# A change to a kernel

A Trainium2 kernel in raw Bass. Each change is traced through the code before it is run; then its result is given, and at the end why.

## The kernel

This version passes the check below. Parts that the changes do not touch are left out, as marked.

~~~python
import concourse.bass as bass
from concourse import mybir
from contextlib import ExitStack
import numpy as np
_INS = ['x', 'ctx_768', 'mask_BxS2_bk0', 'L0_xattn_Wq', 'L0_xattn_bq', 'L0_xattn_Wk', 'L0_xattn_bk', 'L0_xattn_Wv',
        'L0_xattn_bv', 'L0_xattn_Wo', 'L0_xattn_bo', 'L0_ffn_W1', 'L0_ffn_b1', 'L0_ffn_W2', 'L0_ffn_b2',
        'L1_xattn_ln_x_g', 'L1_xattn_ln_x_b', 'L1_xattn_ln_l_g', 'L1_xattn_ln_l_b', 'L1_xattn_qn_g', 'L1_xattn_kn_g',
        'L1_xattn_Wq', 'L1_xattn_Wkv', 'L1_xattn_Wlkv', 'L1_xattn_Wo', 'L1_xattn_bo', 'L1_ffn_gate_w', 'L1_ffn_gate_b',
        'L1_ffn_w1', 'L1_ffn_b1', 'L1_ffn_w3', 'L1_ffn_b3', 'L1_ffn_w2', 'L1_ffn_b2', 'L1_ffn_sw1', 'L1_ffn_sb1',
        'L1_ffn_sw3', 'L1_ffn_sb3', 'L1_ffn_sw2', 'L1_ffn_sb2']
class Chain:
    def __init__(self, eng, sem):
        self.eng, self.sem, self.base, self.n, self.at, self.per = eng, sem, 0, 0, None, 0
    def loop(self, at, per):
        self.at, self.per, self.n = at, per, 0
    def done(self, turns):
        assert self.n == self.per, (self.n, self.per)
        self.base += turns * self.per
        self.at, self.n = None, 0
    def __call__(self, instruction):
        instruction.then_inc(self.sem, 1)
        self.n += 1
        if self.at is None:
            self.base, self.n = self.base + 1, 0
            self.eng.wait_ge(self.sem, self.base)
# ... lines 26 to 32 stand in the diff
    SK, DC = ins['ctx_768'].shape[1:]
    T = B * S // P
    TB = S // P
    KC = D // P
    SKB = B * SK
    HID = ins['L0_ffn_W1'].shape[0]
    HC = HID // P
    DH = ins['L1_xattn_qn_g'].shape[0]
    NH = D // DH
    QKV = 3 * D
    E = ins['L1_ffn_gate_w'].shape[0]
    I2 = ins['L1_ffn_w1'].shape[2]
    I = I2 // 2
    IC = I // P
# ... lines 47 to 49 left out
    DA = DH + 1
# ... lines 51 to 53 left out
    BIG = 1e30
    ALPHA, LIMIT = 1.702, 7.0
    WEXP = 2 * KC * I2 + IC * D
    OFF1, OFF3, OFF2 = 0, KC * I2, 2 * KC * I2
    SHARED = E
    SHARED_AT = E - 1
    NB = 2 * I2 + D
    ctx = ExitStack()
    with ctx:
        ctx.enter_context(nc.allow_non_contiguous_dma(reason="short bias columns"))
        def sb(name, shape, dt=f32):
            return ctx.enter_context(nc.sbuf_tensor(name, shape, dt))
        def sem(name):
            return ctx.enter_context(nc.semaphore(name))
        moe_in = nc.dram_tensor("moe_in", (SLOTS * P, D), f32, kind="Internal").ap()
        moe_x = nc.dram_tensor("moe_x", (T * P, D), f32, kind="Internal").ap()
# ... lines 70 to 75 stand in the diff
        class Words:
            def __init__(self, buf, at, end):
                self.buf, self.at, self.end = buf, at, end
            def take(self, n, parts=None, dt=None):
                a, words = self.at, n if dt is None else (n + 1) // 2
                self.at += words
                assert self.at <= self.end, (self.at, self.end)
                v = self.buf[:, a:a + words]
                if dt is not None:
                    v = v.bitcast(dt)
                return v if parts is None else v.rearrange("p (a b) -> p a b", a=parts)
        scr = Words(wexp, WEXP, SHARED_AT * WEXP)
        qkv = scr.take(T * QKV, T)
        mark = scr.at
        scr.at = WEXP
        w1_raw = scr.take(HC * D, HC)
        w2_raw = scr.take(KC * HID, KC)
        w1T = scr.take(KC * HID, KC, bf16)
        w2T = scr.take(HC * D, HC, bf16)
        b1_all = scr.take(HID)
        h_f = [scr.take(HID) for _ in range(2)]
        h_q = [scr.take(HID, dt=bf16) for _ in range(2)]
        h_qT = [scr.take(HID, HC, bf16) for _ in range(2)]
        assert scr.at <= mark
# ... lines 100 to 136 stand in the diff
        xq = [ax.take(D, dt=bf16) for _ in range(2)]
        xqT = [ax.take(D, KC, bf16) for _ in range(2)]
        p0 = ax.take(4 * SK, 4)
        ckv = ax.take(B * 2 * D, B)
        b2_all, bo1_all, gate_raw = ax.take(D), ax.take(D), ax.take(D)[0:E]
        ax.at = 0
        x_in = [ax.take(D) for _ in range(2)]
# ... lines 144 to 153 left out
        ident = sb("ident", [P, P])
        ident_b = sb("ident_b", [P, P], bf16)
        ones = sb("ones", [P, P])
        ones_b = sb("ones_b", [P, P], bf16)
        before = sb("before", [P, P], bf16)
        bias_b = sb("bias_b", [96, NB], bf16)
        hot_sh = sb("hot_sh", [96, P], bf16)
        sm = Words(small, 0, 800)
        stats = sm.take(T * 6, T)
        mv = sm.take((T + B) * 2, T + B)
        root_a, root_s, root_t, rstd = (sm.take(T * 2 * NH + 2 * NH) for _ in range(4))
# ... lines 165 to 167 left out
        gateb = sb("gateb", [P, E])
        cols = sm.take(40)
        bk0, bv0, bq0 = cols[:, 0:2], cols[:, 2:4], cols[:, 4:6]
        lg, lb, xg, xb = cols[:, 6:8], cols[:, 8:10], cols[:, 10:12], cols[:, 12:14]
        qg, kg = cols[:, 14:15], cols[:, 15:16]
        wsum, wsc, winv = cols[:, 16:18], cols[:, 18:20], cols[:, 20:22]
        amax, aden, arow = cols[:, 22:24], cols[:, 24:26], cols[:, 26:28]
# ... lines 175 to 189 stand in the diff
        score, biased, sel, cum, pos, row, tmp8 = (rt.take(T * E, T) for _ in range(7))
        big1, big2 = rt.take(T * E * E, T * E), rt.take(T * E * E, T * E)
        sel_b, cum_b, inc_b = (rt.take(T * E, T, bf16) for _ in range(3))
        lower = rt.take(E * E, E)
        cnt, cnt_i, ntile, tend, tstart = (rt.take(E) for _ in range(5))
# ... lines 195 to 202 left out
        slot_i = sb("slot_i", [1, SLOTS], i32)
        hot = sb("hot", [96, SLOTS], bf16)
        eno_i = sb("eno_i", [P, 1], i32)
        eno = sb("eno", [P, 1])
        names = """ld_x ld_l0 ld_ffn ld_l1 ld_route ld_shared ld_e0 ld_mid ld_last const prep_full prep_free
            root_in root_out chain chain_pool
# ... lines 209 to 215 stand in the diff
        s = {n: sem(n) for n in names}
        st_in = [sem(f"ym_in{u}") for u in range(2)]
        mnames = "xin xinT_full xinT prod lifted gated sigd lined hid hT_full hT y ysb hot yout".split()
        m = [{n: sem(f"m{k}_{n}") for n in mnames} for k in range(2)]
# ... lines 220 to 224 left out
        W = ins
# ... lines 226 to 231 left out
        def _(sp):
            def load(dst, src, to):
                sp.dma_start(dst, src).then_inc(s[to], 16)
                NLD[to] = NLD.get(to, 0) + 16
# ... lines 236 to 249 left out
            load(wq_raw[:], W['L1_xattn_Wq'].rearrange("(t p) n -> p t n", p=P), 'ld_l1')
            load(wlkv_raw[:], W['L1_xattn_Wlkv'].rearrange("(t p) n -> p t n", p=P), 'ld_l1')
            load(wkv_raw[:], W['L1_xattn_Wkv'].rearrange("(t p) n -> p t n", p=P), 'ld_l1')
            load(wo_raw[:], W['L1_xattn_Wo'].rearrange("(t p) n -> p t n", p=P), 'ld_l1')
            for dst, w in ((lg, 'L1_xattn_ln_l_g'), (lb, 'L1_xattn_ln_l_b')):
                load(dst, W[w].rearrange("(c p) -> p c", p=P), 'ld_l1')
            for dst, w in ((xg, 'L1_xattn_ln_x_g'), (xb, 'L1_xattn_ln_x_b')):
# ... lines 257 to 265 stand in the diff
            def expert(at, w1, w3, w2, to):
                base = at * WEXP
                for off, w, c in ((OFF1, w1, KC), (OFF3, w3, KC), (OFF2, w2, IC)):
                    n = w.shape[-1]
                    load(wexp[:, base + off:base + off + c * n].rearrange("p (c n) -> p c n", c=c),
                         w.rearrange("(c p) n -> p c n", p=P), to)
            expert(SHARED_AT, W['L1_ffn_sw1'], W['L1_ffn_sw3'], W['L1_ffn_sw2'], 'ld_shared')
            expert(0, W['L1_ffn_w1'][0], W['L1_ffn_w3'][0], W['L1_ffn_w2'][0], 'ld_e0')
            sp.wait_ge(s['const'], 1)
# ... lines 275 to 287 left out
            sp.wait_ge(s['a_oT'], 1)
# ... lines 289 to 296 left out
            def tiles(k, n, src, dst):
                def turn(t, u, first):
                    if not first:
                        sp.wait_ge(m[k]['xinT_full'], t - 1)
                    sp.dma_start(x_in[u], src[bass.ds(t * P, P), :]).then_inc(m_x[k][u], 16)
                def store(t, u):
                    sp.wait_ge(m[k]['ysb'], t + 1)
                    sp.dma_start(dst[bass.ds(t * P, P), :], y_sb[u]).then_inc(m_st[k][u], 16)
# ... lines 305 to 310 left out
                done = (n - 2) // 2 * 2
# ... lines 312 to 325 left out
            for t in range(T):
# ... lines 327 to 330 left out
                if t >= 1:
                    sp.wait_ge(c_used, t)
                    sp.dma_start(outv[:, t - 1, :], x_sb[:, t - 1, :]).then_inc(c_out, 16)
            sp.wait_ge(c_used, T)
            sp.dma_start(outv[:, T - 1, :], x_sb[:, T - 1, :]).then_inc(c_out, 16)
            sp.wait_ge(c_out, 16 * T)
        @block.gpsimd
        def _(pool):
            g = nc.gpsimd
            link = Chain(pool, s['chain_pool'])
            g.memset(zeros[:], 0.0).then_inc(s['const'], 1)
# ... lines 342 to 353 left out
            g.iota(eno_i[:], pattern=[[0, 1]], base=0, channel_multiplier=1).then_inc(s['const'], 1)
            with pool.Fori(0, T) as t:
                pool.wait_ge(s['f_xq'], t + 1)
                g.tensor_tensor(x_sb[:, bass.ds(t, 1), :].rearrange("p a d -> p (a d)"),
                                x_sb[:, bass.ds(t, 1), :].rearrange("p a d -> p (a d)"),
                                b2_all[:], ALU.add).then_inc(s['f_b2'], 1)
            with pool.Fori(0, T) as t:
                pool.wait_ge(s['l_xh'], t + 1)
                g.tensor_tensor(x_sb[:, bass.ds(t, 1), :].rearrange("p a d -> p (a d)"),
                                x_sb[:, bass.ds(t, 1), :].rearrange("p a d -> p (a d)"),
# ... lines 364 to 382 stand in the diff
                    pool.wait_ge(s['r_xT'], i * 2 + u)
                    g.tensor_copy(xn[:, u, :], xm[:, bass.ds(i * 2 + u, 1), :].rearrange("p a d -> p (a d)"))\
                        .then_inc(s['r_x'], 1)
            link(g.memset(lower[:], 1.0))
# ... lines 387 to 400 left out
            def pick(t, u):
                g.tensor_copy(hot_t[u][0:96, :], hot[:, bass.ds(t, 1)].to_broadcast([96, P])).then_inc(m[1]['hot'], 1)
# ... lines 403 to 422 left out
        def _(pe):
            mm = nc.tensor.matmul
            tr = nc.tensor.transpose
            unit = [0]
            def bank():
# ... lines 428 to 431 left out
            pe.wait_ge(s['const'], 2)
# ... lines 433 to 470 left out
            mm(o[:, 0:2], ones[:], wsum, start=True, stop=True).then_inc(s['prep_full'], 1)
# ... lines 472 to 485 left out
            pe.wait_ge(s['ld_l1'], NLD['ld_l1'])
# ... lines 487 to 526 left out
            G = 4
            with pe.Fori(0, B) as b:
                with pe.Fori(0, TB // G) as j:
                    it = b * (TB // G) + j
                    pe.wait_ge(s['g_xn'], it + 1)
# ... lines 532 to 535 left out
                    pe.wait_ge(s['g_xnT'], it + 1)
# ... lines 537 to 542 left out
                    pe.wait_ge(s['g_p'], it + 1)
# ... lines 544 to 546 left out
                    pe.wait_ge(s['g_pT'], it + 1)
# ... lines 548 to 604 left out
            with pe.Fori(0, (T - 4) // 2) as i:
                for u in range(2):
                    proj_in(i * 2 + (3 + u), 1 - u)
                    proj(i * 2 + (2 + u), u, False)
# ... lines 609 to 685 stand in the diff
                    pe.wait_ge(s['r_x'], t + 1)
                    for kc in range(KC):
                        last = tr(pb[u][:, kc * P:(kc + 1) * P], xn[:, u, kc * P:(kc + 1) * P], ident[:])
                    last.then_inc(s['r_xT_full'], 1)
                    pe.wait_ge(s['r_xT'], t + 1)
                    for kc in range(KC):
                        last = mm(pb[2][:, bass.ds(t * E, E)], xnT[:, kc, u * P:(u + 1) * P], gateT[:, kc, :],
# ... lines 693 to 699 stand in the diff
            def mixture(k, n, where, hot_of):
                def bring(t, u, turn):
                    pe.wait_ge(m_x[k][u], turn * 16 + 16)
                    pe.wait_ge(m[k]['xinT'], t)
                    for kc in range(KC):
                        last = tr(pb[4][:, kc * P:(kc + 1) * P], x_in[u][:, kc * P:(kc + 1) * P], ident[:])
# ... lines 706 to 719 left out
                def second(t, u, at):
# ... lines 721 to 724 left out
                    mm(pb[6][:, 0:D], hot_of(u), bias_b[:, 2 * I2:NB], start=False, stop=True).then_inc(m[k]['y'], 1)
                def step(t, u, turn, first, more):
                    at = where(t)
                    at_before = None if first else where(t, True)
                    pe.wait_ge(m[k]['xinT'], t + 1)
                    if k == 1:
                        pe.wait_ge(m[k]['hot'], t + 1)
                    pe.wait_ge(m[k]['gated'], t)
                    product(t, u, 0, at)
                    if not first:
                        hidden_T(t - 1)
                    pe.wait_ge(m[k]['lined'], t)
                    product(t, u, 1, at)
                    if not first:
                        second(t - 1, 1 - u, at_before)
                    if more:
                        bring(t + 1, 1 - u, turn)
# ... lines 742 to 762 left out
        def _(act):
# ... lines 764 to 770 left out
            with act.Fori(0, T // 4) as it:
                act.wait_ge(s['g_xnT_full'], it + 1)
                a(xnT[:, 0, :], pb[0][:], ACT.Copy)
                a(xnT[:, 1, :], pb[1][:], ACT.Copy).then_inc(s['g_xnT'], 1)
                act.wait_ge(s['g_sh'], it + 1)
# ... lines 776 to 778 left out
            def ffn_T(t, u):
                act.wait_ge(s['f_xqT_full'], t + 1)
                a(xqT[u][:].rearrange("p a b -> p (a b)"), pb[7][:].bitcast(bf16)[:, 0:D], ACT.Copy).then_inc(s['f_xqT'], 1)
# ... lines 782 to 784 left out
            def ffn_quant(t, u):
                act.wait_ge(s['f_hqT_full'], t + 1)
                a(h_qT[u][:].rearrange("p a b -> p (a b)"), pb[4 + u][:].bitcast(bf16), ACT.Copy).then_inc(s['f_hqT'], 1)
# ... lines 788 to 800 left out
            def proj_T(t, u, first):
# ... lines 802 to 804 left out
                for kc in range(KC):
                    last = a(xnT[:, kc, u * P:(u + 1) * P], pb[0][:, kc * P:(kc + 1) * P], ACT.Identity,
                             scale=lg[:, kc:kc + 1], bias=lb[:, kc:kc + 1])
                last.then_inc(s['l_xT'], 1)
            def proj_qk(t, u):
                act.wait_ge(s['l_qkv'], t + 1)
                act.wait_ge(s['const'], 2)
# ... lines 812 to 815 left out
            with act.Fori(0, (T - 2) // 2) as i:
                for u in range(2):
                    proj_qk(i * 2 + u, u)
                    proj_T(i * 2 + (2 + u), u, False)
# ... lines 820 to 853 stand in the diff
                    t = i * 2 + u
                    act.wait_ge(s['r_xT_full'], t + 1)
                    for kc in range(KC):
                        last = a(xnT[:, kc, u * P:(u + 1) * P], pb[u][:, kc * P:(kc + 1) * P], ACT.Copy)
                    last.then_inc(s['r_xT'], 1)
            act.wait_ge(s['r_e'], 1)
            a(score[:], score[:], ACT.Exp).then_inc(s['r_exp'], 1)
            def mixture(k, n):
                def tokens(t, u):
                    act.wait_ge(m[k]['xinT_full'], t + 1)
                    a(x_inT[u][:].rearrange("p a b -> p (a b)"), pb[4][:, 0:D], ACT.Copy).then_inc(m[k]['xinT'], 1)
                def lifted(t, side):
                    act.wait_ge(m[k]['prod'], t * 2 + (1 + side))
                    act.wait_ge(m[k]['lined' if side else 'gated'], t)
                    a(lift[side], pb[2 * side + 1][:], ACT.Copy).then_inc(m[k]['lifted'], 1)
                def hidden(t):
                    act.wait_ge(m[k]['hT_full'], t + 1)
                    a(h_moeT[:].rearrange("p a b -> p (a b)"), pb[5][:], ACT.Copy).then_inc(m[k]['hT'], 1)
                def result(t, u, turn):
                    act.wait_ge(m_st[k][u], turn * 16)
                    act.wait_ge(m[k]['y'], t + 1)
                    a(y_sb[u], pb[6][:, 0:D], ACT.Copy).then_inc(m[k]['ysb'], 1)
                def step(t, u, turn, first, more):
                    lifted(t, 0)
                    if not first:
                        hidden(t - 1)
                    act.wait_ge(m[k]['gated'], t + 1)
                    a(sig, gate, ACT.Sigmoid, scale=ALPHA).then_inc(m[k]['sigd'], 1)
                    lifted(t, 1)
                    if not first:
                        result(t - 1, 1 - u, turn)
                    if more:
                        tokens(t + 1, 1 - u)
# ... lines 887 to 899 left out
        def _(ve):
# ... lines 901 to 918 left out
            ve.wait_ge(s['const'], 2)
# ... lines 920 to 935 left out
            v.tensor_scalar(root_a[:, 0:T + B], mv[:, :, 1], LN_EPS, None, ALU.add).then_inc(s['root_in'], 1)
# ... lines 937 to 942 left out
            flat = lambda ap: ap.rearrange("p a b -> p (a b)")
# ... lines 944 to 960 left out
            v.tensor_reduce(wsum[:, 1:2], w2_raw[:], AX.XY, ALU.add, apply_absolute_value=True).then_inc(s['f_pre'], 1)
# ... lines 962 to 978 left out
            for kc in range(KC):
                o = filled()
                free(v.tensor_copy(wT[:, kc, D:QKV], o[:]))
            for kc, n in ((0, P), (1, DCR)):
                o = filled()
                free(v.tensor_copy(wcT[0:n, kc, :], o[0:n, :]))
            for hp in range(NH // 2):
                o = filled()
# ... lines 987 to 993 stand in the diff
            free(v.tensor_scalar(ctxT[0:DCR, 1, :], o[0:DCR, SKB:2 * SKB], xg[0:DCR, 1:2], xb[0:DCR, 1:2], ALU.mult, ALU.add))
            for b in range(B):
                o = filled()
                free(v.tensor_copy(ckv[0:SK, b, :], o[0:SK, :]))
            ve.wait_ge(s['prep_free'], units[0])
            def tile(t):
                return x_sb[:, bass.ds(t, 1), :].rearrange("p a d -> p (a d)")
            def col(ap, t):
# ... lines 1002 to 1007 left out
            with ve.Fori(0, T // 4) as it:
# ... lines 1009 to 1012 left out
                ve.wait_ge(s['g_sc'], it + 1)
                sc = pb[2][:, 0:4 * SK].rearrange("p (a b) -> p a b", a=4)
                link(v.tensor_reduce(mx4, sc, AX.X, ALU.max))
                v.tensor_tensor(p0[:], sc, mx4.unsqueeze(2).to_broadcast([P, 4, SK]), ALU.subtract).then_inc(s['g_sh'], 1)
                ve.wait_ge(s['g_p'], it + 1)
                link(v.tensor_reduce(sums4, p0[:], AX.X, ALU.add))
                link(v.reciprocal(sums4, sums4))
                ve.wait_ge(s['g_pT_full'], it + 1)
                v.tensor_copy(p0T[0:SK, :], pb[3][0:SK, :]).then_inc(s['g_pT'], 1)
                ve.wait_ge(s['g_av'], it + 1)
# ... lines 1023 to 1031 left out
            v.tensor_scalar(root_a[:, 0:T], mv[:, 0:T, 1], LN_EPS, None, ALU.add).then_inc(s['root_in'], 1)
            norm(T, 0.0)
            def ffn_quantise(t, u):
# ... lines 1035 to 1041 left out
                v.tensor_scalar(xq[u][:], xn[:, u, :], MAGIC, QB, ALU.subtract, ALU.min).then_inc(s['f_xq'], 1)
# ... lines 1043 to 1048 left out
            def ffn_requantise(t, u):
# ... lines 1050 to 1056 left out
                v.tensor_scalar(h_q[u], h_f[u], MAGIC, QB, ALU.subtract, ALU.min).then_inc(s['f_hq'], 1)
# ... lines 1058 to 1088 left out
            v.tensor_scalar(root_a[:, 0:T], root_t[:, 0:T], LN_EPS, None, ALU.add).then_inc(s['root_in'], 1)
# ... lines 1090 to 1094 left out
            def proj_kept(t, u):
                ve.wait_ge(s['l_qkv'], t + 1)
                v.tensor_copy(qkv[:, bass.ds(t, 1), 2 * D:QKV].rearrange("p a d -> p (a d)"), pb[2 + 2 * u][:, 0:D]).then_inc(s['l_v'], 1)
# ... lines 1098 to 1117 left out
            link.done((T - 2) // 2)
            proj_kept(T - 2, 0)
            proj_kept(T - 1, 1)
            link(v.tensor_copy(mx4[:, 0:1], hden[:, 0:1]))
            v.tensor_scalar(root_a[:, 0:NSS], ss_l[:, 0:NSS], 1.0 / DH, None, ALU.mult).then_inc(s['root_in'], 1)
# ... lines 1123 to 1164 stand in the diff
                link.loop(t, 1)
                link(statistics(t))
            link.done(T)
            aggregate()
            v.tensor_scalar(root_a[:, 0:T], mv[:, 0:T, 1], LN_EPS, None, ALU.add).then_inc(s['root_in'], 1)
            norm(T, 0.0)
            ve.wait_ge(s['zero'], 16 * SLOTS)
            with ve.Fori(0, T) as t:
                normalise(xm[:, bass.ds(t, 1), :].rearrange("p a d -> p (a d)"), t).then_inc(s['r_norm'], 1)
# ... lines 1174 to 1177 left out
            v.tensor_tensor(score[:], lg3, wide(den16), ALU.subtract).then_inc(s['r_e'], 1)
# ... lines 1179 to 1200 left out
            v.tensor_tensor(cum_b[:], cum[:], sel[:], ALU.subtract).then_inc(s['r_sel'], 1)
# ... lines 1202 to 1227 left out
            v.tensor_copy(hot_sh[:], eno[0:96, 0:1].to_broadcast([96, P])).then_inc(s['r_hot'], 1)
# ... lines 1229 to 1236 left out
            def mixture(k, n):
                def step(t):
                    ve.wait_ge(m[k]['lifted'], t * 2 + 1)
                    ve.wait_ge(m[k]['hid'], t)
                    link(v.tensor_tensor(gate, pb[0][:], lift[0], ALU.mult))
                    v.tensor_scalar(gate, gate, LIMIT, None, ALU.min).then_inc(m[k]['gated'], 1)
                    ve.wait_ge(m[k]['lifted'], t * 2 + 2)
                    link(v.tensor_tensor(line, pb[2][:], lift[1], ALU.mult))
                    v.tensor_scalar(line, line, LIMIT, -LIMIT, ALU.min, ALU.max).then_inc(m[k]['lined'], 1)
                    ve.wait_ge(m[k]['sigd'], t + 1)
                    link(v.tensor_tensor(sig, sig, gate, ALU.mult))
                    ve.wait_ge(m[k]['hT_full'], t)
                    v.scalar_tensor_tensor(h_moe, line, 1.0, sig, ALU.add, ALU.mult).then_inc(m[k]['hid'], 1)
# ... lines 1250 to 1255 left out
            for t in range(T):
# ... lines 1257 to 1261 left out
                v.tensor_tensor(x_sb[:, t, :], ya[u], ys[u], ALU.add).then_inc(c_used, 1)
# ... lines 1263 to 1277 left out
~~~

## The check

Each version is built for the chip and then run in the instruction-level simulator with its race detector on. The run must end, and the outputs must be finite and agree with the reference within bounds. A version can fail by a data race, a semaphore race, a deadlock, NaN or inf, wrong values, a read of memory that it has not written, or a refusal by the build. The simulator fills memory that was never written with NaN and refuses most reads of bytes that still belong to an earlier tile. The race detector takes semaphore waits and drains, with what follows from them, as order. Queue order serves between TensorE's matmuls and transposes, except in the row-tile case below; on another engine it does not order a compute instruction's write after an earlier compute instruction's read, whatever the distance. It also counts as data races, when nothing orders them, two engines on one PSUM bank and 32-partition quadrant, reads included; two matmuls from different row tiles of one tiling mode into one bank and quadrant; and two Pool instructions in which different Q7 cores both read or both write the same 16 partitions, the cores being counted from each operand's start partition. A wait on an engine's compute instruction covers its earlier compute instructions. Most reads of SBUF or PSUM bytes last written under another tensor's name are refused, padding included.

## Change 1, to the kernel above

~~~diff
--- before.py
+++ after.py
@@ -26,7 +26,7 @@
         else:
             self.eng.wait_ge(self.sem, self.at * self.per + (self.base + self.n))
 def program(nc, ins, out):
-    f32, bf16, i32 = mybir.dt.float32, mybir.dt.bfloat16, mybir.dt.int32
+    f32, bf16, i32, f32r = mybir.dt.float32, mybir.dt.bfloat16, mybir.dt.int32, mybir.dt.float32r
     ALU, ACT, AX = mybir.AluOpType, mybir.ActivationFunctionType, mybir.AxisListType
     P = 128
     B, S, D = ins['x'].shape
@@ -70,6 +70,16 @@
         moe_out = nc.dram_tensor("moe_out", (SLOTS * P, D), f32, kind="Internal").ap()
         moe_sh = nc.dram_tensor("moe_sh", (T * P, D), f32, kind="Internal").ap()
         x_sb = sb("x_sb", [P, T, D])
+        KW = -(-(S + SK) // 8) * 8
+        SPLIT = B * 4 * KW
+        early = ExitStack()
+        early.enter_context(nc.sbuf_tensor("early_rest", [P, SHARED_AT * WEXP - SPLIT], f32))
+        split = lambda name: [early.enter_context(nc.sbuf_tensor(f"{name}{u}", [P, KW], f32r)) for u in range(B)]
+        q_hi = split("q_hi")
+        q_lo = split("q_lo")
+        k_hl = split("k_hl")
+        k_hi = split("k_hi")
+        early.close()
         wexp = sb("wexp", [P, E * WEXP])
         aux = sb("aux", [P, 5250])
         small = sb("small", [P, 800])
@@ -100,37 +110,36 @@
         w1_t = h_f[0].bitcast(bf16).rearrange("p (a b) -> p a b", a=HC)
         w2_t = h_f[1].bitcast(bf16).rearrange("p (a b) -> p a b", a=KC)
         scr.at = mark
-        wT = scr.take(KC * QKV, KC)
-        wcT = scr.take(KC * 2 * D, KC)
         woT = scr.take(NH * (D + 1), NH)
         zeros = scr.take(D)
         mask_u = scr.take(SKB).bitcast(i32)
         first = scr.at
-        QT = [scr.take(S) for _ in range(2)]
-        KT = [scr.take(S + SK) for _ in range(2)]
-        vh = [scr.take((TB + 1) * DA, TB + 1) for _ in range(2)]
-        pT = [scr.take(512) for _ in range(3)]
-        oT = [scr.take(S) for _ in range(2)]
-        qs = [scr.take(TB * DH, TB) for _ in range(2)]
-        ks = [scr.take((TB + 1) * DH, TB + 1) for _ in range(2)]
-        ax = Words(wexp, first, scr.at)
-        l0_wq = ax.take(KC * D, KC)
-        l0_wk = ax.take(2 * D, 2)
-        l0_wv = ax.take(2 * D, 2)
-        l0_wo = ax.take(KC * D, KC)
-        l0_wqT = ax.take(KC * D, KC)
-        ctx_sb = ax.take(B * DC, B)
-        ctxT = ax.take(2 * SKB, 2)
-        kT0 = ax.take(KC * SKB, KC)
-        vT0 = ax.take(KC * SKB, KC)
-        m0 = ax.take(KC * SKB, KC)
-        c0 = ax.take(SKB)
-        vv0 = ax.take(B * D, B)
-        bo0 = ax.take(D)
+        wT = scr.take(KC * QKV, KC)
+        wcT = scr.take(KC * 2 * D, KC)
+        l0_wq = scr.take(KC * D, KC)
+        l0_wk = scr.take(2 * D, 2)
+        l0_wv = scr.take(2 * D, 2)
+        l0_wo = scr.take(KC * D, KC)
+        l0_wqT = scr.take(KC * D, KC)
+        ctx_sb = scr.take(B * DC, B)
+        ctxT = scr.take(2 * SKB, 2)
+        kT0 = scr.take(KC * SKB, KC)
+        vT0 = scr.take(KC * SKB, KC)
+        m0 = scr.take(KC * SKB, KC)
+        c0 = scr.take(SKB)
+        vv0 = scr.take(B * D, B)
+        bo0 = scr.take(D)
         wq_raw = scr.take(KC * D, KC)
         wlkv_raw = scr.take(2 * KC * D, 2 * KC)
         wkv_raw = scr.take(2 * KC * DC, 2 * KC)
         wo_raw = scr.take(KC * D, KC)
+        scr.at = first
+        q_dup = scr.take(TB * P, TB)
+        k_dup = scr.take((TB + 1) * P, TB + 1)
+        vh = [scr.take((TB + 1) * DA, TB + 1) for _ in range(2)]
+        pT = [scr.take(512) for _ in range(3)]
+        oT = [scr.take(S) for _ in range(2)]
+        assert scr.at <= SHARED_AT * WEXP - SPLIT
         ax = Words(aux, 0, 5250)
         xn = ax.take(4 * D, 4)
         xnT = ax.take(KC * 512, KC)
@@ -175,15 +184,14 @@
         hmax, hden, hrow = cols[:, 28:30], cols[:, 30:32], cols[:, 32:34]
         yden = cols[:, 34:36]
         maskc_u = sb("maskc_u", [SK, B], i32)
-        mask_row = sb("mask_row", [P, B, SK])
+        mask_row = sb("mask_row", [1, SKB], bf16)
         mask_col = sb("mask_col", [SK, B])
-        mask_now = sb("mask_now", [SK, 1])
         mx4, sums4 = sm.take(4), sm.take(4)
-        mx3 = sm.take(TB * 3, TB)
+        mx8 = sm.take(TB)
         negm = sm.take(TB)
         p0T = xnT[:, 0, :]
-        cmask = p0[:, 0, :]
-        pb = [ctx.enter_context(nc.psum_tensor(f"bank{n}", [P, 512], f32)) for n in range(8)]
+        banks = ctx.enter_context(nc.psum_tensor("banks", [P, 8 * 512], f32))
+        pb = [banks[:, n * 512:(n + 1) * 512] for n in range(8)]
         rt = Words(wexp, SHARED_AT * WEXP - 7200, SHARED_AT * WEXP)
         NORM_AT = 4
         xm = wexp[:, NORM_AT * WEXP:NORM_AT * WEXP + T * D].rearrange("p (a b) -> p a b", a=T)
@@ -209,7 +217,7 @@
             g_xn g_xnT_full g_xnT g_sc g_sh g_p g_pT_full g_pT g_av
             f_xq f_xqT_full f_xqT f_acc f_pre f_h f_amax f_h127 f_hq f_hqT_full f_hqT f_y f_yout f_b2
             l_xh l_xT_full l_xT l_qkv l_qk l_v l_sq l_ss l_bo
-            a_qk a_v t_full t_free a_mx_full a_mx_free a_negm a_rows a_s_full a_p a_pv a_o a_oT
+            a_qk a_v a_hi a_khi t_full t_free a_mx_full a_mx_free a_negm a_s_full a_p a_pv a_o a_oT
             r_norm r_x r_xT_full r_xT r_logit r_e r_exp r_sel r_pos r_done r_slot r_hot r_bias
             zero xdram scat
             """.split()
@@ -257,9 +265,10 @@
                 load(dst[:, 0:1], W[w][0:P].rearrange("(p a) -> p a", a=1), 'ld_l1')
                 load(dst[0:DCR, 1:2], W[w][P:DC].rearrange("(p a) -> p a", a=1), 'ld_l1')
             for dst, w in ((qg, 'L1_xattn_qn_g'), (kg, 'L1_xattn_kn_g')):
-                load(dst[0:DH], W[w].rearrange("(p a) -> p a", a=1), 'ld_l1')
+                for r in range(0, P, DH):
+                    load(dst[r:r + DH], W[w].rearrange("(p a) -> p a", a=1), 'ld_l1')
             load(bo1_all[:], W['L1_xattn_bo'].partition_broadcast(P), 'ld_l1')
-            load(mask_u, W['mask_BxS2_bk0'].rearrange("b k -> (b k)").partition_broadcast(P), 'ld_l1')
+            load(mask_u[0:1, :], W['mask_BxS2_bk0'].rearrange("b k -> (b k)").rearrange("(a n) -> a n", a=1), 'ld_l1')
             load(maskc_u[:], W['mask_BxS2_bk0'].rearrange("b k -> k b"), 'ld_l1')
             load(gate_raw[:], W['L1_ffn_gate_w'], 'ld_l1')
             load(gateb[:], W['L1_ffn_gate_b'].partition_broadcast(P), 'ld_l1')
@@ -364,19 +373,23 @@
                                 bo1_all[:], ALU.add).then_inc(s['l_bo'], 1)
             pool.wait_ge(s['l_bo'], T)
             for u in range(2):
-                link(g.memset(KT[u][DH:DA, :], 1.0))
+                link(g.memset(k_hl[u][:, S + SK:KW].bitcast(f32), 0.0))
+                link(g.memset(k_hi[u][DH:DA, 0:S + SK].bitcast(f32), 1.0))
                 link(g.memset(vh[u][:, :, DH:DA], 1.0))
-            with pool.Fori(0, B) as b:
-                with pool.Fori(0, NH // 2) as hp:
-                    it = b * (NH // 2) + hp
-                    for u in range(2):
-                        pool.wait_ge(s['a_o'], it * 2)
-                        col = hp * (2 * DH) + (2 * D + u * DH)
-                        g.tensor_copy(vh[u][:, 0:TB, 0:DH], qkv[:, bass.ds(b * TB, TB), bass.ds(col, DH)])
-                        colc = hp * (2 * DH) + (D + u * DH)
-                        g.tensor_copy(vh[u][0:SK, TB, 0:DH],
-                                      ckv[0:SK, bass.ds(b, 1), bass.ds(colc, DH)].rearrange("p a d -> p (a d)"))\
-                            .then_inc(s['a_v'], 1)
+            def head(n, h, b):
+                if n is not None:
+                    pool.wait_ge(s['a_o'], n - 1)
+                col = h * DH + 2 * D
+                g.tensor_copy(vh[b][:, 0:TB, 0:DH], qkv[:, b * TB:(b + 1) * TB, bass.ds(col, DH)])
+                g.tensor_copy(vh[b][0:SK, TB, 0:DH], ckv[0:SK, b, bass.ds(h * DH + D, DH)]).then_inc(s['a_v'], 1)
+                pool.wait_ge(s['a_hi'], 5 if n is None and b == 0 else 10 if n is None else n * 5 + 5)
+                pool.wait_ge(s['const'], 2)
+                g.tensor_copy(k_hi[b][0:DH, 0:S + SK], k_hl[b][0:DH, 0:S + SK]).then_inc(s['a_khi'], 1)
+            head(None, 0, 0)
+            head(None, 0, 1)
+            with pool.Fori(0, NH - 1) as i:
+                for b in range(B):
+                    head(i * 2 + (2 + b), i + 1, b)
             pool.wait_ge(s['r_norm'], T)
             with pool.Fori(0, T // 2) as i:
                 for u in range(2):
@@ -609,77 +622,99 @@
             proj_in(T - 1, 1)
             proj(T - 2, 0, False)
             proj(T - 1, 1, False)
-            USES = 15
             TP = pb[7]
             KTILES = [(c * P, P) for c in range(TB)] + [(S, SK)]
-            with pe.Fori(0, B) as b:
-                with pe.Fori(0, NH // 2) as hp:
-                    it = b * (NH // 2) + hp
-                    for u in range(2):
-                        n = it * 2 + u
-                        use = [0]
-                        def claim():
-                            pe.wait_ge(s['t_free'], n * USES + use[0])
-                            use[0] += 1
-                        pe.wait_ge(s['a_qk'], n + 1)
-                        for half in range(2):
-                            claim()
-                            for j in range(4):
-                                last = mm(TP[0:DH, j * P:(j + 1) * P], qs[u][:, half * 4 + j, :], ident[:], start=True, stop=True)
-                            last.then_inc(s['t_full'], 1)
-                        for half in range(2):
-                            claim()
-                            for j in range(4):
-                                last = mm(TP[0:DH, j * P:(j + 1) * P], ks[u][:, half * 4 + j, :], ident[:], start=True, stop=True)
-                            last.then_inc(s['t_full'], 1)
-                        claim()
-                        mm(TP[0:DH, 0:SK], ks[u][0:SK, TB, :], ident[0:SK, 0:SK], start=True, stop=True).then_inc(s['t_full'], 1)
-                        pe.wait_ge(s['t_free'], n * USES + 5)
-                        for t in range(TB):
-                            for k, (a, w) in enumerate(((0, 512), (512, 512), (S, SK))):
-                                if t == 0:
-                                    pe.wait_ge(s['a_mx_free'], n * (3 * TB))
-                                else:
-                                    pe.wait_ge(s['a_mx_free'], n * (3 * TB) + (3 * t - 2 + k))
-                                mm(pb[k][:, 0:w], QT[u][0:DH, t * P:(t + 1) * P], KT[u][0:DH, a:a + w], start=True, stop=True)\
-                                    .then_inc(s['a_mx_full'], 1)
-                        pe.wait_ge(s['a_negm'], n + 1)
-                        for half in range(2):
-                            claim()
-                            for j in range(4):
-                                t = half * 4 + j
-                                last = mm(TP[DH:DA, j * P:(j + 1) * P], negm[:, t:t + 1], ident[:], start=True, stop=True)
-                            last.then_inc(s['t_full'], 1)
-                        pe.wait_ge(s['t_free'], n * USES + 7)
-                        pe.wait_ge(s['a_v'], n + 1)
-                        NU = 2 * len(KTILES)
-                        def scores(q):
-                            c, half = divmod(q, 2)
-                            a, w = KTILES[c]
-                            if q >= 2:
-                                pe.wait_ge(s['a_p'], n * NU + (q - 1))
-                            mm(pb[3 + q % 2][0:w, :], KT[u][0:DA, a:a + w], QT[u][0:DA, half * 512:(half + 1) * 512],
-                               start=True, stop=True).then_inc(s['a_s_full'], 1)
-                        def values(q):
-                            c, half = divmod(q, 2)
-                            a, w = KTILES[c]
-                            pe.wait_ge(s['a_p'], n * NU + (q + 1))
-                            mm(pb[5 + half][0:DA, :], vh[u][0:w, c, :], pT[q % 3][0:w, :], start=c == 0,
-                               stop=c == len(KTILES) - 1).then_inc(s['a_pv'], 1)
-                        scores(0)
-                        for q in range(NU):
-                            if q + 1 < NU:
-                                scores(q + 1)
-                            if q == 0:
-                                pe.wait_ge(s['a_o'], n)
-                            values(q)
-                        pe.wait_ge(s['a_o'], n + 1)
-                        for t in range(TB):
-                            claim()
-                            mm(TP[:, 0:D + 1], oT[u][0:DA, t * P:(t + 1) * P],
-                               woT[0:DA, bass.ds(hp * 2 + u, 1), :].rearrange("p a d -> p (a d)"), start=True, stop=True)\
-                                .then_inc(s['t_full'], 1)
-                        assert use[0] == USES
+            NU = 2 * len(KTILES)
+            flat = lambda v: v.rearrange("p a b -> p (a b)")
+            def claim(use):
+                if not isinstance(use, int) or use > 0:
+                    pe.wait_ge(s['t_free'], use)
+            def turned(n, use, b, k):
+                if k == 0:
+                    pe.wait_ge(s['a_qk'], n + 1)
+                claim(use + k)
+                if k < 4:
+                    src = q_dup if k < 2 else k_dup
+                    for j in range(4):
+                        last = tr(TP[:, j * P:(j + 1) * P], src[:, (k % 2) * 4 + j, :], ident[:])
+                else:
+                    last = tr(TP[:, 0:SK], k_dup[0:SK, TB, :], ident[0:SK, 0:SK])
+                last.then_inc(s['t_full'], 1)
+            def maxima(n, use, b, t):
+                if t == 0:
+                    pe.wait_ge(s['t_free'], use + 5)
+                if t > 0 or not isinstance(n, int) or n > 0:
+                    pe.wait_ge(s['a_mx_free'], n * TB + t)
+                for a, w in ((0, 512), (512, 512), (S, SK + SK % 2)):
+                    mm(banks[:, a:a + w], q_hi[b][:, t * P:(t + 1) * P], k_hl[b][:, a:a + w], start=True, stop=a < S)
+                mm(banks[:, S:S + SK], ones_b[0:1, :], mask_row[0:1, b * SK:(b + 1) * SK], start=False, stop=True)\
+                    .then_inc(s['a_mx_full'], 1)
+            def minus(n, use, half):
+                if half == 0:
+                    pe.wait_ge(s['a_negm'], n + 1)
+                claim(use + half)
+                for j in range(4):
+                    last = mm(TP[DH:DA, j * P:(j + 1) * P], negm[:, half * 4 + j:half * 4 + j + 1], ident[:], start=True, stop=True)
+                last.then_inc(s['t_full'], 1)
+            def scores(n, b, q):
+                c, half = divmod(q, 2)
+                a, w = KTILES[c]
+                if q >= 2 or not isinstance(n, int) or n > 0:
+                    pe.wait_ge(s['a_p'], n * NU + (q - 1))
+                cols = slice(half * 512, (half + 1) * 512)
+                mm(pb[3 + q % 2][0:w, :], k_hl[b][:, a:a + w], q_hi[b][:, cols], start=True, stop=False)
+                mm(pb[3 + q % 2][0:w, :], k_hi[b][0:DA, a:a + w], q_lo[b][0:DA, cols], start=False, stop=True)\
+                    .then_inc(s['a_s_full'], 1)
+            def values(n, b, q):
+                c, half = divmod(q, 2)
+                a, w = KTILES[c]
+                pe.wait_ge(s['a_p'], n * NU + (q + 1))
+                mm(pb[5 + half][0:DA, :], vh[b][0:w, c, :], pT[q % 3][0:w, :], start=c == 0,
+                   stop=c == len(KTILES) - 1).then_inc(s['a_pv'], 1)
+            def joined(n, h, use, b, t):
+                if t == 0:
+                    pe.wait_ge(s['a_o'], n + 1)
+                claim(use + t)
+                mm(TP[:, 0:D + 1], oT[b][0:DA, t * P:(t + 1) * P], flat(woT[0:DA, bass.ds(h, 1), :]), start=True, stop=True)\
+                    .then_inc(s['t_full'], 1)
+            def step(n, b, h_last, use, first, last):
+                pe.wait_ge(s['t_free'], use)
+                pe.wait_ge(s['a_khi'], n + 1)
+                pe.wait_ge(s['a_v'], n + 1)
+                out_at = use if last else use + 5
+                minus_at = use + 5 if first else use + 5 + TB
+                scores(n, b, 0)
+                for q in range(NU):
+                    if q + 1 < NU:
+                        scores(n, b, q + 1)
+                    if q == 0 and not first:
+                        pe.wait_ge(s['a_o'], n)
+                    values(n, b, q)
+                    if q < 5 and not last:
+                        turned(n + 1, use, 1 - b, q)
+                    if 5 <= q < 5 + TB:
+                        if not last:
+                            maxima(n + 1, use, 1 - b, q - 5)
+                        if not first:
+                            joined(n - 1, h_last, out_at, 1 - b, q - 5)
+                    if q in (15, 16) and not last:
+                        minus(n + 1, minus_at, q - 15)
+            HEADS = B * NH
+            USES = 5 + TB + 2
+            for k in range(5):
+                turned(0, 0, 0, k)
+            for t in range(TB):
+                maxima(0, 0, 0, t)
+            for half in range(2):
+                minus(0, 5, half)
+            step(0, 0, 0, 7, True, False)
+            with pe.Fori(0, NH - 1) as i:
+                step(i * 2 + 1, 1, i, i * (2 * USES) + (USES - 1), False, False)
+                step(i * 2 + 2, 0, i, i * (2 * USES) + (2 * USES - 1), False, False)
+            end = (HEADS - 1) * USES - 1
+            step(HEADS - 1, 1, NH - 1, end, False, True)
+            for t in range(TB):
+                joined(HEADS - 1, NH - 1, end + TB, 1, t)
             with pe.Fori(0, T // 2) as i:
                 for u in range(2):
                     t = i * 2 + u
@@ -693,7 +728,6 @@
                                   start=kc == 0, stop=kc == KC - 1)
                     last.then_inc(s['r_logit'], 1)
             pe.wait_ge(s['r_sel'], 1)
-            flat = lambda v: v.rearrange("p a b -> p (a b)")
             mm(pb[0][:, 0:T * E], before[:], flat(sel_b), start=True, stop=False)
             mm(pb[0][:, 0:T * E], ones_b[:], flat(cum_b), start=False, stop=True)
             mm(pb[1][:, 0:E], ones_b[:], inc_b[:, T - 1, :], start=True, stop=True).then_inc(s['r_pos'], 1)
@@ -820,34 +854,43 @@
             proj_qk(T - 2, 0)
             proj_qk(T - 1, 1)
             root(T * 2 * NH + 2 * NH)
-            USES, NU = 15, 2 * (TB + 1)
-            with act.Fori(0, B) as b:
-                with act.Fori(0, NH // 2) as hp:
-                    it = b * (NH // 2) + hp
-                    for u in range(2):
-                        n = it * 2 + u
-                        dsts = [(QT[u][0:DH, 0:512], qg), (QT[u][0:DH, 512:S], qg), (KT[u][0:DH, 0:512], kg),
-                                (KT[u][0:DH, 512:S], kg), (KT[u][0:DH, S:S + SK], kg)]
-                        for k, (dst, gam) in enumerate(dsts):
-                            act.wait_ge(s['t_full'], n * USES + (k + 1))
-                            a(dst, pb[7][0:DH, 0:dst.shape[-1]], ACT.Copy, scale=gam[0:DH, :]).then_inc(s['t_free'], 1)
-                        for half in range(2):
-                            act.wait_ge(s['t_full'], n * USES + (6 + half))
-                            a(QT[u][DH:DA, half * 512:(half + 1) * 512], pb[7][DH:DA, :], ACT.Copy).then_inc(s['t_free'], 1)
-                        for q in range(NU):
-                            act.wait_ge(s['a_s_full'], n * NU + (q + 1))
-                            if q >= 3:
-                                act.wait_ge(s['a_pv'], n * NU + (q - 2))
-                            else:
-                                act.wait_ge(s['a_pv'], n * NU)
-                            if q < 2 * TB:
-                                a(pT[q % 3], pb[3 + q % 2][:], ACT.Exp).then_inc(s['a_p'], 1)
-                            else:
-                                a(pT[q % 3][0:SK, :], pb[3 + q % 2][0:SK, :], ACT.Exp, bias=mask_now[:])\
-                                    .then_inc(s['a_p'], 1)
-                        act.wait_ge(s['a_pv'], n * NU + NU)
-                        a(oT[u][0:DA, 0:512], pb[5][0:DA, :], ACT.Copy)
-                        a(oT[u][0:DA, 512:S], pb[6][0:DA, :], ACT.Copy).then_inc(s['a_o'], 1)
+            NU = 2 * (TB + 1)
+            HEADS, USES = B * NH, 5 + TB + 2
+            def high(n, use, b, k):
+                act.wait_ge(s['t_full'], use + (k + 1))
+                act.wait_ge(s['const'], 2)
+                dst, gam = ((q_hi[b][:, (k % 2) * 512:(k % 2 + 1) * 512], qg) if k < 2 else
+                            (k_hl[b][:, (k - 2) * 512:min((k - 1) * 512, S + SK)], kg))
+                a(dst, pb[7][:, 0:dst.shape[-1]], ACT.Copy, scale=gam[:, :]).then_inc(s['a_hi'], 1)
+            def minus(use, b, half):
+                act.wait_ge(s['t_full'], use + (half + 1))
+                a(q_lo[b][DH:DA, half * 512:(half + 1) * 512], pb[7][DH:DA, :], ACT.Copy).then_inc(s['t_free'], 1)
+            def step(n, b, use, first, last):
+                minus_at = use + 5 if first else use + 5 + TB
+                for q in range(NU):
+                    act.wait_ge(s['a_s_full'], n * NU + (q + 1))
+                    if q >= 3 or not first:
+                        act.wait_ge(s['a_pv'], n * NU + (q - 2))
+                    if q < 2 * TB:
+                        a(pT[q % 3], pb[3 + q % 2][:], ACT.Exp).then_inc(s['a_p'], 1)
+                    else:
+                        a(pT[q % 3][0:SK, :], pb[3 + q % 2][0:SK, :], ACT.Exp, bias=mask_col[:, b:b + 1]).then_inc(s['a_p'], 1)
+                    if 1 <= q <= 5 and not last:
+                        high(n + 1, use, 1 - b, q - 1)
+                    if q in (16, 17) and not last:
+                        minus(minus_at, 1 - b, q - 16)
+                act.wait_ge(s['a_pv'], n * NU + NU)
+                a(oT[b][0:DA, 0:512], pb[5][0:DA, :], ACT.Copy)
+                a(oT[b][0:DA, 512:S], pb[6][0:DA, :], ACT.Copy).then_inc(s['a_o'], 1)
+            for k in range(5):
+                high(0, 0, 0, k)
+            for half in range(2):
+                minus(5, 0, half)
+            step(0, 0, 7, True, False)
+            with act.Fori(0, NH - 1) as i:
+                step(i * 2 + 1, 1, i * (2 * USES) + (USES - 1), False, False)
+                step(i * 2 + 2, 0, i * (2 * USES) + (2 * USES - 1), False, False)
+            step(HEADS - 1, 1, (HEADS - 1) * USES - 1, False, True)
             root(T)
             with act.Fori(0, T // 2) as i:
                 for u in range(2):
@@ -987,7 +1030,7 @@
                 free(v.tensor_copy(woT[0:DH, 2 * hp:2 * hp + 2, 0:D], o[0:DH, :].rearrange("p (a b) -> p a b", a=2)))
             o = filled()
             free(v.tensor_copy(flat(gateT[:]), o[:, 0:KC * E]))
-            v.tensor_scalar(flat(mask_row[:]), mask_u, BIG, -BIG, ALU.mult, ALU.add)
+            v.tensor_scalar(mask_row[:], mask_u[0:1, :], BIG, -BIG, ALU.mult, ALU.add)
             v.tensor_scalar(mask_col[:], maskc_u[:], BIG, -BIG, ALU.mult, ALU.add).then_inc(s['f_pre'], 1)
             o = filled()
             v.tensor_scalar(ctxT[:, 0, :], o[:, 0:SKB], xg[:, 0:1], xb[:, 0:1], ALU.mult, ALU.add)
@@ -1123,42 +1166,72 @@
             norm(NSS, RMS_EPS)
             rq = rstd[:, 0:T * 2 * NH].rearrange("p (a b) -> p a b", a=T)
             link(v.tensor_scalar(rq[:, :, 0:NH], rq[:, :, 0:NH], float(DH) ** -0.5, None, ALU.mult))
-            USES = 15
+            HEADS, USES = B * NH, 5 + TB + 2
             ve.wait_ge(s['l_bo'], T)
-            with ve.Fori(0, B) as b:
-                with ve.Fori(0, NH // 2) as hp:
-                    it = b * (NH // 2) + hp
-                    link.loop(it, 2 * (TB + 1 + TB))
-                    for u in range(2):
-                        n = it * 2 + u
-                        h = hp * 2 + u
-                        for dst, a0, r0 in ((qs[u][:], 0, 0), (ks[u][:, 0:TB, :], D, NH)):
-                            src = qkv[:, bass.ds(b * TB, TB), bass.ds(hp * (2 * DH) + (a0 + u * DH), DH)]
-                            r = rq[:, bass.ds(b * TB, TB), bass.ds(hp * 2 + (r0 + u), 1)]
-                            v.tensor_tensor(dst, src, r.to_broadcast([P, TB, DH]), ALU.mult)
-                        v.tensor_copy(mask_now[:], mask_col[:, bass.ds(b, 1)])
-                        rc = rstd[0:SK, bass.ds(b * NH + hp * 2 + (T * 2 * NH + u), 1)]
-                        csrc = ckv[0:SK, bass.ds(b, 1), bass.ds(hp * (2 * DH) + u * DH, DH)].rearrange("p a d -> p (a d)")
-                        v.tensor_scalar(ks[u][0:SK, TB, :], csrc, rc, None, ALU.mult).then_inc(s['a_qk'], 1)
-                        for t in range(TB):
-                            for k in range(2):
-                                ve.wait_ge(s['a_mx_full'], n * (3 * TB) + (3 * t + k + 1))
-                                v.tensor_reduce(mx3[:, t, k:k + 1], pb[k][:], AX.X, ALU.max).then_inc(s['a_mx_free'], 1)
-                            ve.wait_ge(s['a_mx_full'], n * (3 * TB) + (3 * t + 3))
-                            v.tensor_tensor(cmask, pb[2][:, 0:SK], mask_row[:, bass.ds(b, 1), :].rearrange("p a d -> p (a d)"), ALU.add)\
-                                .then_inc(s['a_mx_free'], 1)
-                            ve.wait_ge(s['a_mx_free'], n * (3 * TB) + (3 * t + 3))
-                            link(v.tensor_reduce(mx3[:, t, 2:3], cmask, AX.X, ALU.max))
-                        v.tensor_reduce(negm, mx3[:], AX.X, ALU.max, negate=True).then_inc(s['a_negm'], 1)
-                        for t in range(TB):
-                            ve.wait_ge(s['t_full'], n * USES + (8 + t))
-                            link(v.reciprocal(yden[:, 0:1], pb[7][:, D:D + 1]))
-                            row_t = b * TB + t
-                            v.scalar_tensor_tensor(tile(row_t), pb[7][:, 0:D], yden[:, 0:1], tile(row_t), ALU.mult, ALU.add)\
-                                .then_inc(s['t_free'], 1)
-                        ve.wait_ge(s['t_free'], n * USES + USES)
-                        link(v.tensor_copy(yden[:, 1:2], yden[:, 0:1]))
-            link.done(B * NH // 2)
+            def scaled(h, b):
+                for dst, a0, r0 in ((q_dup, 0, 0), (k_dup[:, 0:TB, :], D, NH)):
+                    src = qkv[:, b * TB:(b + 1) * TB, bass.ds(h * DH + a0, DH)].unsqueeze(2).to_broadcast([P, TB, 2, DH])
+                    r = rq[:, b * TB:(b + 1) * TB, bass.ds(h + r0, 1)].unsqueeze(2).to_broadcast([P, TB, 2, DH])
+                    v.tensor_tensor(dst.rearrange("p t (a d) -> p t a d", a=2), src, r, ALU.mult)
+                rc = rstd[0:SK, bass.ds(h + (b * NH + T * 2 * NH), 1)]
+                csrc = ckv[0:SK, b, bass.ds(h * DH, DH)].unsqueeze(1).to_broadcast([SK, 2, DH])
+                v.tensor_scalar(k_dup[0:SK, TB, :].rearrange("p (a d) -> p a d", a=2), csrc, rc, None, ALU.mult)\
+                    .then_inc(s['a_qk'], 1)
+            def low(n, b, k):
+                ve.wait_ge(s['a_hi'], n * 5 + (k + 1))
+                if k < 2:
+                    hi, dst, src, gam = q_hi[b][0:DH], q_lo[b][0:DH], pb[7][0:DH], qg[0:DH, :]
+                else:
+                    hi, dst, src, gam = k_hl[b][DH:P], k_hl[b][DH:P], pb[7][DH:P], kg[DH:P, :]
+                at = slice((k % 2) * 512, (k % 2 + 1) * 512) if k < 4 else slice(S, S + SK)
+                v.scalar_tensor_tensor(dst[:, at], src[:, 0:at.stop - at.start], gam, hi[:, at].bitcast(f32), ALU.mult, ALU.subtract)\
+                    .then_inc(s['t_free'], 1)
+            def maximum(n, t):
+                ve.wait_ge(s['a_mx_full'], n * TB + (t + 1))
+                v.tensor_reduce(mx8[:, t:t + 1], banks[:, 0:S + SK], AX.X, ALU.max).then_inc(s['a_mx_free'], 1)
+            def minus(n):
+                ve.wait_ge(s['a_mx_free'], n * TB + TB)
+                v.tensor_scalar(negm, mx8, -1.0, None, ALU.mult).then_inc(s['a_negm'], 1)
+            def joined(use, b, t):
+                ve.wait_ge(s['t_full'], use + (t + 1))
+                link(v.reciprocal(yden[:, 0:1], pb[7][:, D:D + 1]))
+                x_t = x_sb[:, b * TB + t, :]
+                v.scalar_tensor_tensor(x_t, pb[7][:, 0:D], yden[:, 0:1], x_t, ALU.mult, ALU.add).then_inc(s['t_free'], 1)
+            def step(n, b, use, h_next, first, last, more):
+                if not last:
+                    for k in range(5):
+                        low(n + 1, 1 - b, k)
+                for t in range(TB):
+                    if not last:
+                        maximum(n + 1, t)
+                    if not first:
+                        joined(use if last else use + 5, 1 - b, t)
+                if not last:
+                    minus(n + 1)
+                if more:
+                    scaled(h_next, b)
+            scaled(0, 0)
+            for k in range(5):
+                low(0, 0, k)
+            ve.wait_ge(s['t_free'], 5)
+            scaled(0, 1)
+            for t in range(TB):
+                maximum(0, t)
+            minus(0)
+            step(0, 0, 7, 1, True, False, True)
+            with ve.Fori(0, NH - 2) as i:
+                link.loop(i, 2 * TB)
+                step(i * 2 + 1, 1, i * (2 * USES) + (USES - 1), i + 1, False, False, True)
+                step(i * 2 + 2, 0, i * (2 * USES) + (2 * USES - 1), i + 2, False, False, True)
+            link.done(NH - 2)
+            end = (HEADS - 3) * USES - 1
+            step(HEADS - 3, 1, end, NH - 1, False, False, True)
+            step(HEADS - 2, 0, end + USES, None, False, False, False)
+            end += 2 * USES
+            step(HEADS - 1, 1, end, None, False, True, False)
+            for t in range(TB):
+                joined(end + TB, 1, t)
+            ve.wait_ge(s['t_free'], end + 2 * TB)
             v.tensor_copy(mx4[:, 0:1], yden[:, 0:1]).then_inc(s['a_oT'], 1)
             ve.wait_ge(s['a_oT'], 1)
             with ve.Fori(0, T) as t:
~~~

### Trace

1. The diff, hunk by hunk.
- Header: adds `f32r`.
- Allocation: `early_rest` plus `q_hi`, `q_lo`, `k_hl`, `k_hi` (two each, [128, KW] f32r), closed before `wexp`, so they share its bytes up to `SHARED_AT * WEXP`.
- Scratch: `wT`, `wcT` and the layer-0 buffers move to `first`; `q_dup`, `k_dup`, `vh`, `pT`, `oT` overlay them.
- Small: `mask_row` becomes [1, SKB] bf16, `mx8` replaces `mx3`, and one PSUM tensor `banks` is sliced into `pb`.
- Semaphores: adds `a_hi`, `a_khi`.
- SP: `qg`, `kg` are replicated over 128 partitions, and the mask is loaded to row 0.
- Pool: pad and ones memsets, then `head` per head (`a_v`, `a_khi`).
- PE: heads are pipelined through `turned`, `maxima`, `minus`, `scores`, `values`, `joined` on banks 0-7.
- ACT: `high`, `minus`, the exponentials, `oT`.
- DVE: `scaled`, `low`, `maximum`, `minus`, `joined`.

2. Shapes. `maxima`'s loop and the half slices use 512 twice, so S = 1024, TB = 8, NU = 18, USES = 15. DH = 64 fits the duplicated `q_dup` rows. B = 2 by the static list of heads. The bank widths fit D = 256, NH = 4, HEADS = 8. SK is not printed as a number. `SK + SK % 2` and the memset of `S + SK:KW` only have a purpose for an odd SK, because an even SK reads no pad column.

3. Do the overlaid scratch buffers collide with live readers? Offsets from `first`: `q_dup` 0-1024, `k_dup` 1024-2176, `vh` 2176-3346. The old `wT` is 0-1536 and `wcT` 1536-2560. Pool's `vh` memset therefore meets `wcT`, not `wT`. `wcT` serves the context product whose result DVE copies to `ckv` in preparation, before any `l_xh`. Pool's `pool.wait_ge(s['l_bo'], T)` follows all `l_xh`, so that closes. `q_dup` and `k_dup` meet `wT`, but DVE writes them only after `proj_kept(T - 1, 1)` waited for the last `l_qkv`, so PE has finished reading.

4. Do the bank-7 use numbers agree? Prologue: turns 0-4, minus 5-6. Step 0 has use 7: turns 7-11, minus 12-13, 14 in all. Loop i = 0: step 1 use 14, turns 14-18, joined 19-26, minus 27-28, reaching 29 = 2 * USES - 1. Step 2 starts at 29 and ends at 44 = 30 + 14. Middle trip i = 1 starts at 44. After i = 2 the value is 104 = 7 * 15 - 1. The last step joins at 104-111, the tail at 112-119. DVE waits for `end + 2 * TB` = 120. The three engines agree.

5. Can the interleaving stop? At q = 4 PE needs `t_free` from `low(3)`, which follows ACT's `high(3)` after exponential 4; PE's `values(4)` precedes that claim and needs the same exponential. At q = 5 `maxima` waits for `low(4)`, fed by `high(4)` after exponential 5, whose scores were issued at q = 4. At q = 16 PE issued `scores(17)` before it claims the second minus, and ACT's first minus follows exponential 16. No cycle is found.

6. Ring reuse. `pT[q % 3]` waits for `a_pv` at `n * NU + (q - 2)`, the value product of q - 3; 18 is a multiple of 3, so it also holds across heads. Score banks 3 and 4 at a new head wait for `n * NU - 1` and `n * NU`, their last exponentials. Banks 5 and 6 wait for `a_o` = n. Banks 0-2 wait for `a_mx_free` = n * 8 + t. `oT`, `q_dup`, `negm` and `yden` are each rewritten behind a PE signal posted after their reads. These are ordered.

7. Are the arithmetic and operands right? `q_hi` holds the high part twice over 128 rows. `k_hl` is high in rows 0-63 and the remainder in 64-127. `q_lo` times `k_hi` adds the cross term, and row 64 adds minus the maximum. The mask is added by a bf16 product onto bank 2, and its masked keys also carry the exponential's bias. `low` takes one PSUM tensor and one SBUF tensor, with scalar and tensor in the same quadrant. The DVE reduction over 1024 + SK columns spans three banks; the Trainium skill's advanced-details page says one instruction may read several banks.

8. Who writes every byte that `maxima` reads? Its third product is `k_hl[b][:, a:a + w]` with `(S, SK + SK % 2)`. For SK = 77, as an example of an odd size, that is columns 1024 to 1101 inclusive. ACT's `high` for k = 4 writes up to `S + SK`, that is to column 1100. DVE's `low` writes the same columns. Column 1101 has a single writer under this name: Pool's `link(g.memset(k_hl[u][:, S + SK:KW].bitcast(f32), 0.0))`.

9. What orders PE's first read after that memset? PE runs `turned(0, 0, 0, k)`, then `maxima(0, 0, 0, t)`. Before t = 0 PE has waited for `a_qk` >= 1 and `t_free` >= 5. `a_qk` comes from DVE's `scaled`, behind `ve.wait_ge(s['l_bo'], T)`. `t_free` 1-5 come from `low`, behind ACT's `a_hi`. ACT waits for `t_full` and `const` >= 2.
The latest Pool events reachable on this path are the T increments of `l_bo`, and the memset comes after Pool's own wait for them. `const` is signalled at the start of the kernel. The memset increments only `chain_pool`, on which Pool itself waits. The first Pool signals after it are `a_v` and `a_khi`.

10. Does PE take one of those early enough? `pe.wait_ge(s['a_khi'], n + 1)` and the `a_v` wait stand in `step`. `step(0, 0, 0, 7, True, False)` comes after all eight `maxima(0, ...)` and both `minus` calls. So the read of `k_hl[0]`'s pad column by head 0 has no order with Pool's write. The opposite direction is open too: Pool waits for nothing from these products before that memset. The pad's product lands in bank 2 beyond the reduced columns, so values would likely stay right, yet the two SBUF accesses remain unordered.

11. Is the second buffer affected? Head 1's `maxima` runs inside `step(0)`, after `a_v` >= 1. Pool posts `a_v` only after every linked memset of the `for u in range(2)` loop, both buffers included. `k_hl[1]` is ordered, and so are later reads of `k_hl[0]`. The ones row of `k_hi` and the ones column of `vh` are first read in `step`, after the same waits. The hole is head 0 only.

12. Remaining places. Pool's `k_hi` copy waits for `a_hi` = 5, 10, then n * 5 + 5, and for `a_o` = n - 1, covering the older scores. It reads rows 0-63 while DVE writes rows 64-127. `a_oT` follows the last `t_free`, so SP's expert loads and the `xm` and `rt` writes come after PE's reads of the shared bytes.

13. Weighing. The semaphore counts, rings and split arithmetic hold. The one fault found is the pad column of `k_hl[0]`, read by PE in head 0's `maxima` with no path from Pool's memset. It rests on SK being odd, which the rounding expression strongly suggests. A race detector based on waits should report it whenever the memset runs before the read, however far apart the two are. A builder objection to the aliased f32r tensors is possible, but nothing printed supports one. The forecast is a data race.

Verdict before the run: it fails with a data race (chance of passing: 12 in 100).

### Result

The version failed with a data race.

~~~text
RaceCondition: Single-core race (core 0)
READ(k_hl0) without proper synchronization with prior op WRITE(k_hl0) which is Pool instruction #50, but this READ is only synchronized with Pool instructions through #49.
Prior Instruction I-415 :  PL Memset wait:S[l_bo]>=16 out=[dt.float32@k_hl0_set+1101:[[1104, 128], [1, 3]]] mode=Const constant=0  update:S[chain_pool]++1
Current Instruction I-1228 :  PE Matmult out=[dt.float32@banks_set+1024:[[4096, 128], [1, 78]]] in=[dt.float32r@k_hl0_set+1024:[[1104, 128], [1, 78]], dt.float32r@q_hi0_set:[[1104, 128], [1, 128]]] start_tensor_calc=True stop_tensor_calc=False tile_size=(128, 128) tile_position=(0, 0) 
~~~

## Trying a fix

Steps 8 to 10 found this. The WRITE is Pool's pad memset of `k_hl0` (+1101, 3 columns, Pool #50); the READ is head 0's third `maxima` product, 78 columns from +1024. The first `a_v` follows every linked memset of the `for u in range(2)` loop and needs no maxima, so waiting for it before those products supplies the missing order.

~~~diff
--- before.py
+++ after.py
@@ -704,4 +704,5 @@
             for k in range(5):
                 turned(0, 0, 0, k)
+            pe.wait_ge(s['a_v'], 1)
             for t in range(TB):
                 maxima(0, 0, 0, t)
~~~

Every head 0 maxima product now follows an `a_v` increment that comes after both pad memsets. Pool reaches it from `l_bo` alone, without `a_o` or `a_hi`, so no cycle arises, and no semaphore count changes. The same threshold is already awaited in `step(0)`. The remaining risk is a second fault hidden by the early stop: a later ordering across the reused buffers, the f32r accuracy, or bytes aliased under two names. The printed orders look closed. Chance of passing: 77 in 100.

The patched version passed the check.

The pass confirms that the added `a_v` wait orders the pad's first read, that no second fault was hidden and that values stay within bounds; the patched version was not run on a chip. The patch cures the fault for the check. It keeps the whole change, and gives up only the overlap of head 0's maxima products with Pool's `k_hi` and `vh` memsets, the pad memset of `k_hl[1]` and the first `vh` copies, which `a_v` also covers. No other printed place needs the same mend.

## Why change 1 failed

The deciding rule is the check's: only semaphore waits, drains and what follows from them order two engines. The earlier kernel had no pad column. Its only Pool-written row of `KT`, the ones row, was first read after the `a_v` wait.

A chip lacks the order too, but the extra product lands in column 77 of bank 2, which `banks[:, 0:S + SK]` leaves out, so by the code the output is unharmed (not run).

On a chip. Only the checker objects to this; by the code and the pages no harm to the result on a chip follows (not run).

The trace in hindsight. The forecast before the first run was right, and by the real cause. Steps 8 to 10 decided it: the single writer of the pad column, the walk back to `l_bo`, and the late `a_khi` and `a_v` waits. The recounts of steps 4 and 6 hold: 120 uses of bank 7 and 18 exponentials per head.

SK = 77 was an example in step 8 and odd size an inference in step 13; the message settles both. The build's view of the aliased f32r tensors, left open in step 13, is settled by the simulator run having started, and the patched version's pass shows that the check accepts them.

To carry over. When a read is widened over bytes that another engine writes, such as a pad column, find their writer and check that the very first reader is ordered, by its own wait or through other engines' waits, after a signal that covers that write, not only after one that the writing engine posted earlier.
